# A change to a kernel

A Trainium2 kernel in raw Bass. Each change is traced through the code before it is run; then its result is given, and at the end why.

## The inputs

From the reference program:

~~~python
kernel_name = 'mk_recurrent_d1_jaxref_r8_36ad3b'
~~~

The reference program's inputs, by name, type and shape:

~~~text
L0_attn_X: float32 [2, 1024, 256]
L0_attn_S_n: float32 [2, 256]
L0_attn_W_Q: float32 [256, 256]
L0_attn_hh_b: float32 [256]
L0_attn_gn_weight: float32 [256]
L0_attn_gn_bias: float32 [256]
L0_ffn_Wr: float32 [32, 256]
L0_ffn_br: float32 [32]
L0_ffn_W1: float32 [32, 128, 256]
L0_ffn_W2: float32 [32, 256, 128]
L0_ffn_Ws1: float32 [256, 256]
L0_ffn_Ws2: float32 [256, 256]
~~~

## The kernel

This version passes the check below. Parts that the changes do not touch are left out, as marked.

~~~python
import numpy as np
import concourse.bass as bass
from concourse import mybir
from contextlib import ExitStack
ALU = mybir.AluOpType
ACT = mybir.ActivationFunctionType
AX = mybir.AxisListType
PE_ONLY = [mybir.EngineType.PE]
F32 = mybir.dt.float32
F16 = mybir.dt.float16
I32 = mybir.dt.int32
P = 128
B, T, D = 2, 1024, 256
KC = D // P
E, M = 32, 128
SH = 256
NS = SH // M
N = NS + E
G, EG = 8, E // 8
KG, K = 4, 6
NT = B * T // P
J = 4
NCH = NT // J
# ... lines 24 to 28 left out
DENSE = (4, 2, 0, 0)
BLOCKS = [c for c in range(NCH) if DENSE[c]]
dense_tiles = lambda c: range(c * J, c * J + DENSE[c])
routed_tiles = lambda c: range(c * J + DENSE[c], (c + 1) * J)
ROUTED = [j for c in range(NCH) for j in routed_tiles(c)]
NR = len(ROUTED)
ROUTED_CHUNKS = [c for c in range(NCH) if len(routed_tiles(c))]
seeds_of = lambda b: slice(E * sum(DENSE[c] for c in BLOCKS[:b]), E * sum(DENSE[c] for c in BLOCKS[:b + 1]))
experts_in = lambda c: J // DENSE[c]
first_routed = lambda c: sum(len(routed_tiles(i)) for i in range(c))
PAIRS = NT // 2
TILES = (K * P * NR + E * (P - 1)) // P
GROUPS = (TILES + J - 1) // J
tiles_of = lambda g: range(g * J, min((g + 1) * J, TILES))
# ... lines 43 to 47 left out
XRING = 8
TRING = 8
HP = 2
HRING = 4
YRING = 3
KRING = 12
# ... lines 54 to 60 stand in the diff
SCALE = 2.5
MARK = 4.0
NONE = -1.0
# ... lines 64 to 66 left out
def units():
    early = [("dense", BLOCKS[0], u) for u in range(NS)]
    early += [("shared", c, u) for c in ROUTED_CHUNKS for u in range(NS)]
    dense = [("dense", BLOCKS[0], u) for u in range(NS, N)]
    dense += [("dense", c, u) for c in BLOCKS[1:] for u in range(0, N, experts_in(c))]
    out, n = list(early), LEAD
# ... lines 73 to 79 stand in the diff
def build(nc, x, wts, wr, br, wq, hh_b, gn, cos, sin, consts, out, xtab, ytab, gtab):
    with ExitStack() as ctx:
        def sb(name, shape, dt=F32):
            return ctx.enter_context(nc.sbuf_tensor(name, shape, dt))
        def bank(name, shape, dt=F32):
            return ctx.enter_context(nc.psum_tensor(name, shape, dt))
        def sem(name):
            return ctx.enter_context(nc.semaphore(name))
# ... lines 88 to 102 left out
        ident = cst[:, 0:P]
        iota = cst[:, 2 * P:3 * P]
        row_id = cst[:, 3 * P:3 * P + NT]
# ... lines 106 to 108 left out
        iota6 = sb("iota6", [P, P, K], F16)
# ... lines 110 to 129 left out
        gseed = sb("gseed", [P, sum(DENSE) * E])
        gwork = sb("gwork", [P, sum(DENSE) * E])
# ... lines 132 to 163 left out
        slot = sb("slot", [P, NR, K], I32)
        slot_a = sb("slot_a", [P, NR, K], I32)
        slot_b = sb("slot_b", [P, NR, K], I32)
        fa = sb("fa", [P, NR, K], F16)
# ... lines 168 to 174 stand in the diff
        xt = xgt[:, XRING * 2 * D:(XRING + TRING) * 2 * D].rearrange("p (a h r) -> p a h r", h=2 * KC, r=P)
        hots = xgt[:, 0:2 * OHRING * P * K].rearrange("p (w s r k) -> p w s r k", w=2, k=K, r=P)
# ... lines 177 to 183 stand in the diff
        hlo = sb("hlo", [P, HRING, CH], F16)
        hp = bank("hp", [P, HP, CH])
        rot = bank("rot", [P, 3, 2, D])
# ... lines 187 to 190 left out
        flat_q = bp[:, :, :].rearrange("p a d -> p (a d)")
        flat_g = flat(0)
# ... lines 193 to 200 left out
        xg_landed = [sem(f"xg_landed{s}") for s in range(XRING)]
# ... lines 202 to 220 left out
        groot_ready = sem("groot_ready")
        gt_turned = sem("gt_turned")
        gt_ready = sem("gt_ready")
        prefix_ready = sem("prefix_ready")
        count_ready = sem("count_ready")
        nt_ready = sem("nt_ready")
        base_ready = sem("base_ready")
# ... lines 228 to 234 stand in the diff
        w_scaled = sem("w_scaled")
        wlo_pool = sem("wlo_pool")
        wlo_dve = sem("wlo_dve")
# ... lines 238 to 245 left out
        l2_done = sem("l2_done")
        shared_out = sem("shared_out")
        y_out = sem("y_out")
        y_act = sem("y_act")
# ... lines 250 to 254 left out
        hpre_ready = sem("hpre_ready")
# ... lines 256 to 264 left out
        UNITS, EARLY = units()
        NU = len(UNITS)
        unit_at = {u: k for k, u in enumerate(UNITS)}
        dense_at = [k for k, u in enumerate(UNITS) if u[0] == "dense" and u[2] >= NS]
        dense_no = {k: n for n, k in enumerate(dense_at)}
        def width(k):
            kind, i, u = UNITS[k]
            return P * (len(tiles_of(i)) if kind == "slots" else J if kind == "dense" else J - DENSE[i])
        pairs_of = lambda tiles: [tiles[h:h + 2] for h in range(0, len(tiles), 2)]
        leaves = {}
        for k, (kind, i, u) in enumerate(UNITS):
            if kind == "slots":
                leaves[k] = pairs_of(tiles_of(i))
            elif kind == "shared" and u == NS - 1:
                leaves[k] = pairs_of(routed_tiles(i))
        exits = [(k, h) for k in sorted(leaves) for h in range(len(leaves[k]))]
        exit_no = {kh: n for n, kh in enumerate(exits)}
        slot_exits = [kh for kh in exits if UNITS[kh[0]][0] == "slots"]
        store_no = {kh: v for v, kh in enumerate(slot_exits)}
        exit_by_act = lambda k, h: h == 1 and UNITS[k][1] % 2 == 1 and len(leaves[k]) > 1
        y_act_before = lambda v: sum(exit_by_act(*kh) for kh in slot_exits[:v])
        shared_bank = lambda h: 1 + h
        shared_no = {kh: v for v, kh in enumerate(kh for kh in exits if kh not in store_no)}
# ... lines 288 to 293 stand in the diff
        VAR_AT = lambda p: Q_AT(p) + 4
        ROOT_AT = lambda h: VAR_AT(HALF * h + HALF - 1) + 1
        NORM_AT = lambda p: ROOT_AT(p // HALF) + NEWTON + p % HALF
        TURN_AT = lambda p: BIAS_AT(PAIRS - 1) + 1 + 2 * p
        SM_AT = lambda p: TURN_AT(p) + 1
        WK_AT = lambda i: EARLY + LEAD + 3 + i
# ... lines 300 to 306 stand in the diff
            if j in ROUTED:
                whole = ADD_AT + K * (ROUTED.index(j) + 1) // 2
            else:
# ... lines 310 to 312 left out
        finish_at, after = {}, 0
# ... lines 314 to 323 left out
        by_act = lambda k: k < EARLY or UNITS[k][0] == "slots"
        act_relus = lambda k: sum(by_act(i) for i in range(k))
        PLACED = EARLY + NR // 2
        def wait_relu(engine, k):
            if by_act(k):
# ... lines 329 to 335 stand in the diff
                engine.wait_ge(lo_dve, dve_lows(k + 1))
            else:
                engine.wait_ge(lo_pool, k + 1 - dve_lows(k + 1))
        def wait_split(engine, s):
            if s < POOL_STEPS:
                engine.wait_ge(wlo_pool, s + 1)
            else:
                engine.wait_ge(wlo_dve, s - POOL_STEPS + 1)
        def wait_y(engine, v):
            if exit_by_act(*slot_exits[v]):
# ... lines 346 to 368 stand in the diff
                    engine.wait_ge(xt_copied, leaves[k][h][-1] + 1)
                else:
                    wait_y(engine, store_no[k, h])
        @block.sync
        def _(sp):
# ... lines 374 to 388 left out
            def load_gate(n):
                if n >= GRING:
                    wait_relu(sp, dense_at[n - GRING])
                kind, c, u = UNITS[dense_at[n]]
                w = P * DENSE[c]
                sp.dma_start(gate_bc[:, n % GRING, :].rearrange("p (u w) -> p u w", w=w),
                             gtab[BLOCKS.index(c), u - NS:u - NS + experts_in(c), 0:w].partition_broadcast(P))\
                  .then_inc(g_landed[n % GRING], 16)
            def store_y(k):
                for h, own in enumerate(leaves[k]):
                    v = store_no[k, h]
                    wait_y(sp, v)
                    sp.dma_start(ytab[own[0] * P:(own[-1] + 1) * P, :].rearrange("(a p) d -> p a d", p=P),
                                 ysb[:, v % YRING, 0:len(own), :]).then_inc(y_stored[v % YRING], 16)
            def load_again(c):
                sp.wait_ge(l1_done, LAST + 1)
# ... lines 405 to 408 left out
            W_LOADS = {EARLY: 10, EARLY + 1: 11, EARLY + 2: 12, EARLY + 3: 13, PLACED: 14, PLACED + 1: 15, PLACED + 2: 16}
# ... lines 410 to 419 left out
            def store_gates(b):
                sp.wait_ge(gt_ready, b + 1)
                sp.dma_start(gtab[b, :, 0:P * DENSE[BLOCKS[b]]], gt[:, 0:P * DENSE[BLOCKS[b]]]).then_inc(gt_stored, 16)
# ... lines 423 to 427 left out
            store_gates(0)
# ... lines 429 to 433 left out
            f = 0
            for k in range(EARLY, END + 1):
                if k in dense_no and dense_no[k] + GRING < len(dense_at):
# ... lines 437 to 447 stand in the diff
                if 3 <= k - LAST < 3 + NCH:
                    load_again(AGAIN[k - LAST - 3])
            assert f == NT
# ... lines 451 to 453 left out
        def _(pool):
# ... lines 455 to 463 left out
            def scale_w(s):
                pool.wait_ge(w_landed[s % WRING], 16 * (s // WRING + 1))
                flat_w = wst[:, s % WRING, :, :].rearrange("p u w -> p (u w)")
                nc.gpsimd.tensor_scalar(flat_w, flat_w, W_SCALE, None, ALU.mult).then_inc(w_scaled, 1)
# ... lines 468 to 470 left out
                    op = nc.gpsimd.tensor_tensor(wt[:, s * WSTEP + u, 1, :], wst[:, s % WRING, u, :],
                                                 wt[:, s * WSTEP + u, 0, :], ALU.subtract)
                op.then_inc(wlo_pool, 1)
# ... lines 474 to 481 stand in the diff
                    nc.gpsimd.tensor_tensor(t, r, own, ALU.mult)
                    pool.drain()
                    nc.gpsimd.tensor_tensor(t, t, r, ALU.mult)
                    pool.drain()
                    nc.gpsimd.tensor_scalar(t, t, -0.5, 1.5, ALU.mult, ALU.add)
# ... lines 487 to 494 stand in the diff
                                        hhi[:, k % HRING, 0:width(k)], ALU.subtract).then_inc(lo_pool, 1)
            nc.gpsimd.memset(power[:, :], -0.5)
# ... lines 497 to 508 left out
            gate_root(0)
            low_h(1)
            low_w(1)
            for s in range(2, POOL_STEPS):
# ... lines 513 to 525 stand in the diff
                                             bass.IndirectOffsetOnAxis(ids[:, a:a + 1], 0))\
                  .then_inc(xg_landed[a % XRING], 16)
            for s in range(YRING):
                pool.wait_ge(y_stored[s], 16 * len(range(s, len(slot_exits), YRING)))
            pool.wait_ge(wlo_dve, WSTEPS - POOL_STEPS)
            def gather_result(n):
                if n >= AHEAD:
                    pool.wait_ge(yk_used, n - AHEAD + 1)
                nc.gpsimd.indirect_dma_start(yk[:, n % KRING, :], None, ytab,
                                             bass.IndirectOffsetOnAxis(slot[:, n // K, n % K:n % K + 1], 0))\
                  .then_inc(yk_landed[n % KRING], 16)
            for n in range(NR * K):
                gather_result(n)
        @block.scalar
        def _(act):
            def normalise(c):
                act.wait_ge(rstd_ready, c + 1)
                for j in range(c * J, (c + 1) * J):
                    if j >= J:
                        act.wait_ge(xlo_ready, j - J + 1)
                    nc.scalar.activation(xn[:, j % J, :], xs[:, j, :], ACT.Identity, scale=rstd[:, j:j + 1],
# ... lines 547 to 550 left out
            def high_x(j):
                act.wait_ge(xn_ready, j + 1)
                nc.scalar.activation(xn16[:, j, 0, :], xn[:, j % J, :], ACT.Copy).then_inc(xhi_ready, 1)
            def copy_x(c):
                for i in (2 * c, 2 * c + 1):
                    act.wait_ge(xt_ready, i + 1)
                    own = xh[:, :, :, 2 * i * P:(2 * i + 2) * P].rearrange("p h k (t r) -> p t (h k) r", t=2)
                    nc.scalar.activation(own, turned(i % 2), ACT.Copy).then_inc(xh_ready, 1)
            def tanh_z(c):
# ... lines 560 to 562 left out
                nc.scalar.activation(th[:, c % 2, :, :].rearrange("p j e -> p (j e)"), flat_q[:, 0:J * E], ACT.Tanh,
                                     scale=0.5 / WR_SCALE).then_inc(th_ready, 1)
            def high_w(s):
                act.wait_ge(w_landed[s % WRING], 16 * (s // WRING + 1))
                if s < SCALED:
                    act.wait_ge(w_scaled, s + 1)
                    nc.scalar.activation(wt[:, s * WSTEP:(s + 1) * WSTEP, 0, :], wst[:, s % WRING, :, :], ACT.Copy)\
                      .then_inc(whi_ready, 1)
                elif s < POOL_STEPS:
                    nc.scalar.activation(wst[:, s % WRING, :, :], wst[:, s % WRING, :, :], ACT.Copy, scale=W_SCALE)
                    act.drain()
                    nc.scalar.activation(wt[:, s * WSTEP:(s + 1) * WSTEP, 0, :], wst[:, s % WRING, :, :], ACT.Copy)\
                      .then_inc(whi_ready, 1)
                else:
                    nc.scalar.activation(wt[:, s * WSTEP:(s + 1) * WSTEP, 0, :], wst[:, s % WRING, :, :], ACT.Copy,
                                         scale=W_SCALE).then_inc(whi_ready, 1)
            def copy_gates(b):
                n = DENSE[BLOCKS[b]]
                act.wait_ge(gt_turned, b + 1)
# ... lines 582 to 588 stand in the diff
                if k >= HP:
                    wait_lo(act, k - HP)
                nc.scalar.activation(hf[:, k % HP, 0:width(k)], hp[:, k % HP, 0:width(k)], ACT.Relu).then_inc(relu_act, 1)
            def square(k):
                gated = k in dense_no
                wait_relu(act, k)
                nc.scalar.activation(hf[:, k % HP, 0:width(k)], hf[:, k % HP, 0:width(k)], ACT.Square,
                                     scale=W_SCALE ** (-0.5 if gated else -1.0))
            def high(k):
                act.drain()
                nc.scalar.activation(hhi[:, k % HRING, 0:width(k)], hf[:, k % HP, 0:width(k)], ACT.Copy)\
                  .then_inc(hi_done, 1)
            def copy_slots(k, h):
                own = leaves[k][h]
                act.wait_ge(t_done, own[-1] + 1)
                if own[0] >= TRING:
                    act.wait_ge(l1_done, unit_at[("slots", (own[0] - TRING) // J, 0)] + 1)
                at = own[0] % TRING
                nc.scalar.activation(xt[:, at:at + len(own), :, :], turned(bank_of["turn", k, h])[:, 0:len(own), :, :], ACT.Copy)\
                  .then_inc(xt_copied, len(own))
            def leave_shared(k):
                for h, own in enumerate(leaves[k]):
                    act.wait_ge(l2_done, exit_no[k, h] + 1)
                    nc.scalar.activation(acc[:, own[0]:own[-1] + 1, :], rot[:, shared_bank(h), 0:len(own), :], ACT.Copy,
                                         scale=1.0 / W_SCALE).then_inc(shared_out, 1)
            def leave_slots(k, h):
                own, v = leaves[k][h], store_no[k, h]
                act.wait_ge(l2_done, exit_no[k, h] + 1)
                if v >= YRING:
                    act.wait_ge(y_stored[v % YRING], 16 * (v // YRING))
                nc.scalar.activation(ysb[:, v % YRING, 0:len(own), :], rot[:, bank_of["leave", k, h], 0:len(own), :], ACT.Copy).then_inc(y_act, 1)
            def leave_sum(c):
                for h, own in enumerate(pairs_of(dense_tiles(c))):
                    act.wait_ge(sum_done, BLOCKS.index(c) + 1)
                    nc.scalar.activation(acc[:, own[0]:own[-1] + 1, :], dp[:, h, 0:len(own), :], ACT.Copy,
                                         scale=1.0 / W_SCALE).then_inc(sum_out, 1)
            def silu_sum(j):
                f = FINISH.index(j)
                if j in ROUTED:
                    act.wait_ge(yk_used, K * (ROUTED.index(j) + 1))
# ... lines 629 to 634 left out
            nc.scalar.activation(id16[:, :], ident, ACT.Copy)
            nc.scalar.activation(brhi[:, :], br_sb[:, :], ACT.Copy, scale=WR_SCALE)
            nc.scalar.activation(wrhi[:, :, :], wr_sb[:, :, :], ACT.Copy, scale=WR_SCALE).then_inc(consts_ready, 1)
            nc.scalar.activation(tri16[:, :], cst[:, P:2 * P], ACT.Copy)
            nc.scalar.activation(incl16[:, :], cst[0:E, 3 * P + NT:3 * P + NT + E], ACT.Copy)
            nc.scalar.activation(iota6[:, :, :], iota.unsqueeze(2).broadcast_to([P, P, K]), ACT.Copy).then_inc(consts_ready, 1)
# ... lines 641 to 661 left out
            for k in range(2, EARLY):
                early(k)
                if k - 2 in leaves:
                    leave_shared(k - 2)
                if k == 3:
                    copy_gates(0)
                high_w(k)
# ... lines 669 to 675 stand in the diff
                    if by_act(k):
                        relu(k)
                        act.drain()
                    square(k)
                if k + 2 < NU and UNITS[k + 2][0] == "slots":
# ... lines 681 to 683 left out
                if k - 2 in leaves and UNITS[k - 2][0] == "shared":
                    leave_shared(k - 2)
                if k < WRING + POOL_STEPS:
# ... lines 687 to 698 stand in the diff
                for p in pairs_at(k, MEAN_AT):
                    act.wait_ge(hd_ready, p + 1)
                    nc.scalar.activation(hh[:, :, :], hd_of(p), ACT.Square).then_inc(hsq_ready, 1)
                for p in pairs_at(k, SM_AT):
                    act.wait_ge(st_ready, p + 1)
                    for ch in range(KC):
                        op = nc.scalar.activation(sm[:, p // J * 2 * J + ch * J + p % J, :],
                                                  bp[:, ch, :], ACT.Identity,
                                                  scale=gn_sb[:, ch:ch + 1], bias=gn_sb[:, 2 + ch:3 + ch])
                    op.then_inc(sm_ready, 1)
                for c in BLOCKS:
# ... lines 710 to 714 left out
        def _(pe):
            def transpose_x(i):
                if i >= 2:
                    pe.wait_ge(xh_ready, i - 1)
                for q in range(2):
                    j = 2 * i + q
                    pe.wait_ge(xlo_ready, j + 1)
                    for half in range(2):
                        for kc in range(KC):
                            mm = nc.tensor.transpose(turned(i % 2)[:, q, half * KC + kc, :],
                                                     xn16[:, j, half, kc * P:(kc + 1) * P], id16[:, :])
                mm.then_inc(xt_ready, 1)
            def router(c):
# ... lines 728 to 730 left out
                for q in range(J):
                    o = flat_q[:, q * E:(q + 1) * E]
                    own = by_quad(xh)[:, :, :, c, :, q]
                    nc.tensor.matmul(o, ones16[0:1, :], brhi[:, :], start=True, stop=False)
                    nc.tensor.matmul(o, ones16[0:1, :], brlo[:, :], start=False, stop=False)
                    for kc in range(KC):
                        nc.tensor.matmul(o, own[:, 0, kc, :], wrlo[:, kc, :], start=False, stop=False)
                        nc.tensor.matmul(o, own[:, 1, kc, :], wrhi[:, kc, :], start=False, stop=False)
                        mm = nc.tensor.matmul(o, own[:, 0, kc, :], wrhi[:, kc, :], start=False, stop=(kc == KC - 1))
                mm.then_inc(logits_ready, 1)
# ... lines 741 to 750 stand in the diff
                pe.wait_ge(selm_ready, ROUTED_CHUNKS.index(c) + 1)
                nc.tensor.matmul(prefix[:, n0 * E:n1 * E], tri16[:, :], selm[:, n0:n1, :].rearrange("p j e -> p (j e)"),
                                 start=True, stop=False, skip_group_check=True)
                for i in range(n1 - 1):
                    first = max(i + 1, n0)
                    mm = nc.tensor.matmul(prefix[:, first * E:n1 * E], ones16[:, :],
                                          selm[:, i, :].unsqueeze(1).broadcast_to([P, n1 - first, E]),
                                          start=False, stop=(i == n1 - 2), skip_group_check=True)
                mm.then_inc(prefix_ready, 1)
            def count():
                pe.wait_ge(th_ready, NCH)
                for i in range(NR):
                    mm = nc.tensor.matmul(flat_q[0:E, 0:1], selm[:, i, :], ones16[:, 0:1], start=(i == 0), stop=(i == NR - 1))
                mm.then_inc(count_ready, 1)
            def bases():
                pe.wait_ge(nt_ready, 1)
                nc.tensor.matmul(flat_q[:, P:P + E], ntf[:, :], tri16[0:E, 0:E], start=True, stop=True, skip_group_check=True)
                nc.tensor.matmul(flat_q[0:E, 2 * P:2 * P + 1], incl16[:, :], ntf[:, 0:1], start=True, stop=True,
                                 skip_group_check=True).then_inc(base_ready, 1)
            def experts():
                pe.wait_ge(gt_ready, 1)
                pe.wait_ge(step_ready, 1)
                nc.tensor.matmul(flat_g[0:1, 0:P], ones16[0:E, 0:1], step_sb[:, :], start=True, stop=True,
# ... lines 774 to 782 stand in the diff
            weights = wt[:, :, :, :].rearrange("p n h w -> p (n h w)")
            W2 = D
            LO = WCOLS
            at = {}
            def turn_slots(k, h):
                own = leaves[k][h]
                wait_bank(pe, "turn", k, h)
                for q, a in enumerate(own):
                    pe.wait_ge(xg_landed[a % XRING], 16 * (a // XRING + 1))
                    for half in range(2):
                        for kc in range(KC):
                            mm = nc.tensor.transpose(turned(bank_of["turn", k, h])[:, q, half * KC + kc, :],
                                                     xg[:, a % XRING, half, kc * P:(kc + 1) * P], id16[:, :])
                    mm.then_inc(t_done, 1)
            def first(k):
                kind, i, u = UNITS[k]
                if k >= HP:
                    wait_relu(pe, k - HP)
                if kind == "slots":
                    if i == 0:
                        pe.wait_ge(eoff_ready, 1)
                        pe.wait_ge(wlo_dve, WSTEPS - POOL_STEPS)
                    tiles = tiles_of(i)
                    at[k] = nc.values_load_multi_w_load_instructions(
                        eoff[0:1, tiles[0]:tiles[0] + len(tiles)], engines=PE_ONLY, min_val=NS * WOFF,
                        max_val=(N - 1) * WOFF,
                        skip_runtime_bounds_check_because="the vector engine holds it between these")[1]
                    for q, a in enumerate(tiles):
                        pe.wait_ge(xt_copied, a + 1)
                        o = hp[:, k % HP, q * P:(q + 1) * P]
                        for kc in range(KC):
# ... lines 814 to 817 left out
                            mm = nc.tensor.matmul(o, lo, xt[:, a % TRING, kc, :], start=False, stop=(kc == KC - 1))
                else:
                    wait_split(pe, u // WSTEP)
                    own = slice(0, DENSE[i]) if kind == "dense" else slice(DENSE[i], J)
                    experts = range(u, u + (experts_in(i) if kind == "dense" else 1))
                    w = width(k) // len(experts)
                    for n, e in enumerate(experts):
                        o = hp[:, k % HP, n * w:(n + 1) * w]
                        for kc in range(KC):
                            hi, lo = wt[:, e, 0, kc * M:(kc + 1) * M], wt[:, e, 1, kc * M:(kc + 1) * M]
                            xhi, xlo = by_quad(xh)[:, 0, kc, i, :, own], by_quad(xh)[:, 1, kc, i, :, own]
                            nc.tensor.matmul(o, hi, xhi, start=(kc == 0), stop=False)
                            nc.tensor.matmul(o, hi, xlo, start=False, stop=False)
                            mm = nc.tensor.matmul(o, lo, xhi, start=False, stop=(kc == KC - 1))
                mm.then_inc(l1_done, 1)
            def second_slots(k, h):
                own = leaves[k][h]
                wait_lo(pe, k)
                wait_bank(pe, "leave", k, h)
                for q, a in enumerate(own):
                    o = rot[:, bank_of["leave", k, h], q, :]
                    s = a - tiles_of(UNITS[k][1])[0]
                    cols = slice(s * P, (s + 1) * P)
                    hi = weights[:, bass.ds(at[k][s] + W2, D)]
                    lo = weights[:, bass.ds(at[k][s] + (LO + W2), D)]
                    nc.tensor.matmul(o, hhi[:, k % HRING, cols], hi, start=True, stop=False, skip_group_check=True)
                    nc.tensor.matmul(o, hlo[:, k % HRING, cols], hi, start=False, stop=False, skip_group_check=True)
                    mm = nc.tensor.matmul(o, hhi[:, k % HRING, cols], lo, start=False, stop=True, skip_group_check=True)
                mm.then_inc(l2_done, 1)
            def second_shared(k):
                wait_lo(pe, k)
                n = J - DENSE[UNITS[k][1]]
                for h, own in enumerate(leaves[k]):
                    before = [v for (i, b), v in shared_no.items() if b == h and v < shared_no[k, h]]
                    if before:
                        pe.wait_ge(shared_out, before[-1] + 1)
                    elif h == 1:
                        pe.wait_ge(eoff_ready, 1)
                    for q in range(len(own)):
                        o = rot[:, shared_bank(h), q, :]
                        for u in range(NS):
# ... lines 859 to 863 left out
                            mm = nc.tensor.matmul(o, hhi[:, s, hcols], lo, start=False, stop=(u == NS - 1),
                                                  skip_group_check=True)
                    mm.then_inc(l2_done, 1)
            def second_dense(k):
                kind, c, u = UNITS[k]
                wait_lo(pe, k)
                if u == 0 and c != BLOCKS[0]:
                    pe.wait_ge(sum_out, sum(1 for i, h in sums if i < c))
                w = P * DENSE[c]
                for n in range(experts_in(c)):
                    e = u + n
                    hi, lo = wt[:, e, 0, W2:W2 + D], wt[:, e, 1, W2:W2 + D]
                    for q in range(DENSE[c]):
                        o = dp[:, q // 2, q % 2, :]
                        hcols = slice(n * w + q, (n + 1) * w, DENSE[c])
# ... lines 879 to 881 left out
                        mm = nc.tensor.matmul(o, hhi[:, k % HRING, hcols], lo, start=False, stop=(e == N - 1),
                                              skip_group_check=True)
                if k == last_of[c]:
                    mm.then_inc(sum_done, 1)
            def queries(p):
                if p == 0:
# ... lines 888 to 893 stand in the diff
                    for kc in range(KC):
                        hi, lo = xh[:, 0, kc, cols], xh[:, 1, kc, cols]
                        nc.tensor.matmul(o, hi, wqhi[:, kc, :], start=(kc == 0), stop=False, skip_group_check=True)
                        nc.tensor.matmul(o, hi, wqlo[:, kc, :], start=False, stop=False, skip_group_check=True)
                        mm = nc.tensor.matmul(o, lo, wqhi[:, kc, :], start=False, stop=(kc == KC - 1),
                                              skip_group_check=True)
                mm.then_inc(q_ready, 1)
            def turn_branch(p):
# ... lines 902 to 904 left out
                else:
                    pe.wait_ge(hpre_ready, PAIRS)
                for ch in range(KC):
                    for half in range(2):
                        mm = nc.tensor.transpose(bp[:, ch, half * P:(half + 1) * P], hd_of(p)[:, half, ch * P:(ch + 1) * P], ident)
                mm.then_inc(st_ready, 1)
# ... lines 911 to 918 left out
            for k in range(2, NU + 3):
# ... lines 920 to 928 left out
                if k == 6:
                    bases()
                if k == 7:
# ... lines 932 to 938 stand in the diff
                    turn_slots(k + 1, 1)
                if 2 <= k < NU:
                    first(k)
                before = UNITS[k - 2][0] if 2 <= k < NU + 2 else ""
                if k >= 3 and UNITS[k - 3][0] == "dense":
# ... lines 944 to 955 stand in the diff
                    turn_branch(p)
        @block.vector
        def _(dve):
            def spread(c):
# ... lines 960 to 968 left out
                nc.vector.tensor_scalar(vare[:, cols], mv[:, cols, 1], 1e-5, None, ALU.add).then_inc(var_ready, 1)
            def shifts(c):
                cols = slice(c * J, (c + 1) * J)
                dve.wait_ge(root_ready, c + 1)
                nc.vector.scalar_tensor_tensor(shift[:, cols], mv[:, cols, 0], -1.0, rstd[:, cols], ALU.mult, ALU.mult)\
                  .then_inc(rstd_ready, 1)
            def pick(c):
                dve.wait_ge(th_ready, c + 1)
                dve.drain()
                nc.vector.tensor_scalar(ss[:, :, :], th[:, c % 2, :, :], 0.5, 0.5, ALU.mult, ALU.add)
                dve.drain()
                s4 = ss[:, :, :].rearrange("p j (g e) -> p (j g) e", e=EG)
                nc.vector.tensor_tensor(pr[:, :, 0:3], s4[:, :, 0:3], s4[:, :, 1:4], ALU.add)
                nc.vector.tensor_tensor(pr[:, :, 3:5], s4[:, :, 0:2], s4[:, :, 2:4], ALU.add)
                nc.vector.tensor_tensor(pr[:, :, 5:6], s4[:, :, 0:1], s4[:, :, 3:4], ALU.add)
# ... lines 984 to 997 left out
                nc.vector.tensor_tensor(by_group(masked), by_group(ss),
                                        gmask[:, :, :].unsqueeze(3).broadcast_to([P, J, G, EG]), ALU.mult)
# ... lines 1000 to 1003 left out
                nc.vector.memset(top_e[:, :, K:8], NONE)
# ... lines 1005 to 1008 left out
                if c in ROUTED_CHUNKS:
                    nc.vector.tensor_scalar(selm[:, first_routed(c):first_routed(c + 1), :], emark[:, DENSE[c]:J, 0:E],
                                            MARK, None, ALU.is_ge).then_inc(selm_ready, 1)
                nc.vector.scalar_tensor_tensor(gate[:, c * J:(c + 1) * J, :], emark[:, :, 0:E], MARK, ss[:, :, :],
                                               ALU.is_ge, ALU.mult).then_inc(picked, 1)
            def weigh(c):
                own = gate[:, c * J:(c + 1) * J, :]
# ... lines 1016 to 1024 left out
                if c in BLOCKS:
# ... lines 1026 to 1030 left out
                    nc.vector.tensor_scalar(gseed[:, cols].bitcast(I32), gwork[:, cols].bitcast(I32), -1.0, float(MAGIC),
                                            ALU.mult, ALU.add).then_inc(gate_ready, 1)
# ... lines 1033 to 1055 left out
            def add_bias(p):
# ... lines 1057 to 1061 left out
                nc.vector.scalar_tensor_tensor(hpre[:, :, ROPE:D], bp[:, :, ROPE:D], 0.0, bias(ROPE, D),
                                               ALU.max, ALU.add).then_inc(hpre_ready, 1)
            def group_mean(p):
# ... lines 1065 to 1069 left out
                nc.vector.scalar_tensor_tensor(grouped(hd_of(p)), per_group(gmean), -1.0 / GW, grouped(hh),
                                               ALU.mult, ALU.add).then_inc(hd_ready, 1)
# ... lines 1072 to 1074 left out
            def group_root(step):
# ... lines 1076 to 1082 left out
                else:
# ... lines 1084 to 1087 left out
                    nc.vector.scalar_tensor_tensor(grstd, gnewt, 1.5, grstd, ALU.add, ALU.mult)
            def group_norm(p):
                dve.drain()
                nc.vector.tensor_tensor(grouped(hd_of(p)), grouped(hd_of(p)), per_group(grstd[:, of_pair(p)]), ALU.mult)\
                  .then_inc(hnorm_ready, 1)
            def slot_gates(i):
                n = min(2, NR - i)
                j = ROUTED[i]
                e = eq[:, 0:n, :, :]
                nc.vector.tensor_tensor(e, dest[:, i:i + n, :].unsqueeze(2).broadcast_to([P, n, K, E]),
                                        top_s[:, i:i + n, 0:K].unsqueeze(3).broadcast_to([P, n, K, E]), ALU.is_equal)
                dve.drain()
                nc.vector.tensor_tensor(e, e, gate[:, j:j + n, :].unsqueeze(2).broadcast_to([P, n, K, E]), ALU.mult)
                dve.drain()
                nc.vector.tensor_reduce(wk[:, i:i + n, :], e, AX.X, ALU.add)
            def relu(k):
# ... lines 1104 to 1107 left out
                if k in dense_no:
                    n = dense_no[k]
                    dve.wait_ge(g_landed[n % GRING], 16 * (n // GRING + 1))
                    op = nc.vector.scalar_tensor_tensor(o, z, 0.0, gate_bc[:, n % GRING, :], ALU.max, ALU.mult)
# ... lines 1112 to 1114 left out
            def low(k):
                dve.wait_ge(hi_done, k + 1)
                nc.vector.scalar_tensor_tensor(hlo[:, k % HRING, 0:width(k)], hf[:, k % HP, 0:width(k)], 1.0,
                                               hhi[:, k % HRING, 0:width(k)], ALU.mult, ALU.subtract).then_inc(lo_dve, 1)
            def leave_slots(k, h):
                own, v = leaves[k][h], store_no[k, h]
                dve.wait_ge(l2_done, exit_no[k, h] + 1)
                if v >= YRING:
                    dve.wait_ge(y_stored[v % YRING], 16 * (v // YRING))
                elif v == 0:
                    dve.wait_ge(wlo_pool, POOL_STEPS)
                nc.vector.tensor_copy(ysb[:, v % YRING, 0:len(own), :], rot[:, bank_of["leave", k, h], 0:len(own), :]).then_inc(y_out, 1)
            def add(n):
                j = ROUTED[n // K]
# ... lines 1129 to 1131 left out
                nc.vector.scalar_tensor_tensor(acc[:, j, :], yk[:, n % KRING, :], wk[:, n // K, n % K:n % K + 1],
                                               acc[:, j, :], ALU.mult, ALU.add).then_inc(yk_used, 1)
                dve.drain()
            def finish(j):
# ... lines 1136 to 1138 left out
                nc.vector.tensor_tensor(acc[:, j, :], tz[:, f % 2, :], sm[:, j, :], ALU.mult)
                dve.drain()
                dve.wait_ge(x_again[j // J], 16)
                nc.vector.tensor_tensor(xb[:, j, :], acc[:, j, :], xb[:, j, :], ALU.add).then_inc(rows_ready, 1)
            def one_hot(i):
# ... lines 1144 to 1156 stand in the diff
            nc.vector.scalar_tensor_tensor(brlo[:, :], br_sb[:, :], WR_SCALE, brhi[:, :], ALU.mult, ALU.subtract)
            nc.vector.scalar_tensor_tensor(wrlo[:, :, :], wr_sb[:, :, :], WR_SCALE, wrhi[:, :, :],
                                           ALU.mult, ALU.subtract).then_inc(split_ready, 1)
# ... lines 1160 to 1165 left out
            for c in range(NCH):
                pick(c)
                if c == BLOCKS[0]:
                    weigh(c)
            dve.wait_ge(count_ready, 1)
            nc.vector.tensor_scalar(cnt[:, :], flat_q[0:E, 0:1], float(P - 1), None, ALU.add)
# ... lines 1172 to 1174 left out
            nc.vector.tensor_copy(ntf[:, :], cnt[:, :].broadcast_to([E, P])).then_inc(nt_ready, 1)
            for c in BLOCKS[1:]:
                weigh(c)
            dve.wait_ge(base_ready, 1)
            nc.vector.tensor_copy(incl[:, :], flat_q[0:E, 2 * P:2 * P + 1])
            nc.vector.tensor_copy(base_sb[:, :], flat_q[:, P:P + E])
# ... lines 1181 to 1183 left out
            nc.vector.scalar_tensor_tensor(dest[:, :, :], base_sb[:, :].unsqueeze(1).broadcast_to([P, NR, E]), float(P),
                                           prefix[:, 0:NR * E].rearrange("p (j e) -> p j e", e=E), ALU.mult, ALU.add)
            dve.drain()
            nc.vector.scalar_tensor_tensor(dest[:, :, :], dest[:, :, :], 1.0, selm[:, :, :], ALU.add, ALU.mult)
# ... lines 1188 to 1191 left out
            nc.vector.tensor_scalar(slot[:, :, :], top_s[:, :, 0:K], -1.0, None, ALU.add)
# ... lines 1193 to 1196 left out
            nc.vector.tensor_copy(fa[:, :, :], slot_a[:, :, :])
            nc.vector.tensor_copy(fb[:, :, :], slot_b[:, :, :])
            dve.wait_ge(eid_ready, 1)
            nc.vector.tensor_scalar(eoff[:, :], flat_g[0:1, 0:P], float(E - 1), float(WOFF), ALU.min, ALU.mult)
            dve.drain()
            nc.vector.tensor_scalar(eoff[:, :], eoff[:, :], float(NS * WOFF), None, ALU.add).then_inc(eoff_ready, 1)
            dve.wait_ge(consts_ready, 2)
            for i in range(NR):
                one_hot(i)
# ... lines 1206 to 1214 stand in the diff
                                           ALU.mult, ALU.subtract).then_inc(wqlo_ready, 1)
# ... lines 1216 to 1227 stand in the diff
                for c in ROUTED_CHUNKS:
                    if c not in BLOCKS and k == PLACED + 5 + c:
                        weigh(c)
# ... lines 1231 to 1248 left out
                for n in range(adds_by(k - 1), adds_by(k)):
                    add(n)
# ... lines 1251 to 1294 left out
~~~

## The check

Each version is built for the chip and then run in the instruction-level simulator with its race detector on. The run must end, and the outputs must be finite and agree with the reference within bounds. A version can fail by a data race, a semaphore race, a deadlock, NaN or inf, wrong values, a read of memory that it has not written, or a refusal by the build. The simulator fills memory that was never written with NaN and refuses most reads of bytes that still belong to an earlier tile.

## Change 1, to the kernel above

~~~diff
--- before.py
+++ after.py
@@ -54,7 +54,7 @@
 AHEAD = 5
 OHRING = 4
 GRING = 3
-LEAD = 12
+LEAD = 10
 W_SCALE = 64.0
 WQ_SCALE = 256.0
 WR_SCALE = 64.0
@@ -73,7 +73,7 @@
     out += dense[:LEAD]
     for g in range(GROUPS):
         out.append(("slots", g, 0))
-        if g % 3:
+        if g % 3 and g < GROUPS - 4:
             out.append(dense[n])
             n += 1
     return out + dense[n:], len(early)
@@ -168,7 +168,8 @@
         fb = sb("fb", [P, NR, K], F16)
         ids = sb("ids", [P, P], I32)
         eq = sb("eq", [P, 2, K, E])
-        root = eq[:, 0, 0:J, :]
+        root_of = lambda b: gwork[:, seeds_of(b)].rearrange("p (j e) -> p j e", e=E)
+        gates_bank = lambda b: flat_g if b == 0 else flat_q
         wk = sb("wk", [P, NR, K])
         xgt = sb("xgt", [P, (XRING + TRING) * 2 * D], F16)
         xg = xgt[:, 0:XRING * 2 * D].rearrange("p (a h d) -> p a h d", h=2, d=D)
@@ -177,7 +178,7 @@
         wq_sb = xgt[:, 2 * OHRING * P * K:2 * OHRING * P * K + 2 * KC * D].bitcast(F32).rearrange("p (k d) -> p k d", d=D)
         spare = xgt[:, 2 * OHRING * P * K + 2 * KC * D:2 * OHRING * P * K + 2 * KC * D + 2 * P].bitcast(F32)
         xb = xgt[:, :].bitcast(F32).rearrange("p (j d) -> p j d", d=D)
-        one_a = hots[:, 0]
+        one_a = hots[:, 0, :, 0:TILES]
         one_b = hots[:, 1]
         hf = sb("hf", [P, HP, CH])
         hhi = sb("hhi", [P, HRING, CH], F16)
@@ -228,7 +229,9 @@
         step_ready = sem("step_ready")
         eid_ready = sem("eid_ready")
         eoff_ready = sem("eoff_ready")
-        one_ready = sem("one_ready")
+        tile_ready = sem("tile_ready")
+        place_ready = sem("place_ready")
+        row_ready = sem("row_ready")
         one_used = sem("one_used")
         ids_ready = sem("ids_ready")
         whi_ready = sem("whi_ready")
@@ -288,6 +291,8 @@
         sums = [(c, h) for c in BLOCKS for h in range(len(pairs_of(dense_tiles(c))))]
         last_of = {c: unit_at[("dense", c, N - experts_in(c))] for c in BLOCKS}
         Q_AT = lambda p: EARLY + LEAD - 1 + 3 * p
+        GATES_PAIR = 3
+        GATES_AT = Q_AT(GATES_PAIR)
         ROT_AT = lambda p: Q_AT(p) + 1
         BIAS_AT = lambda p: Q_AT(p) + 2
         MEAN_AT = lambda p: Q_AT(p) + 3
@@ -300,7 +305,7 @@
         assert SM_AT(PAIRS - 1) < NU and ROOT_AT(0) + NEWTON - 1 <= VAR_AT(HALF)
         assert all(TURN_AT(p) > NORM_AT(p) for p in range(PAIRS))
         LAST = unit_at[("slots", GROUPS - 1, 0)]
-        ADD_AT = LAST + 6
+        ADD_AT = LAST + 5
         adds_by = lambda k: max(0, min(NR * K, 2 * (k - ADD_AT + 1)))
         def sums_at(j):
             pair = j // (2 * J) * J + j % J
@@ -329,7 +334,7 @@
                 engine.wait_ge(relu_act, act_relus(k + 1))
             else:
                 engine.wait_ge(relu_dve, k + 1 - act_relus(k + 1))
-        low_by_dve = lambda k: k >= PLACED
+        low_by_dve = lambda k: k >= PLACED - 1
         dve_lows = lambda k: sum(low_by_dve(i) for i in range(k))
         def wait_lo(engine, k):
             if low_by_dve(k):
@@ -346,23 +351,24 @@
                 engine.wait_ge(y_act, y_act_before(v + 1))
             else:
                 engine.wait_ge(y_out, v + 1 - y_act_before(v + 1))
+        left_at = lambda i: i + (1 if i == LAST else 2)
+        leaving = lambda k: [i for i in (k - 2, k - 1) if i in leaves and UNITS[i][0] == "slots" and left_at(i) == k]
         uses = []
         for k in range(NU + 2):
             if k + 1 in leaves and UNITS[k + 1][0] == "slots" and len(leaves[k + 1]) > 1:
                 uses.append(("turn", k + 1, 1))
-            if k - 2 in leaves and UNITS[k - 2][0] == "slots":
-                uses.append(("leave", k - 2, 0))
+            uses += [("leave", i, 0) for i in leaving(k) if i != LAST]
             if k + 2 in leaves and UNITS[k + 2][0] == "slots":
                 uses.append(("turn", k + 2, 0))
-            if k - 2 in leaves and UNITS[k - 2][0] == "slots" and len(leaves[k - 2]) > 1:
-                uses.append(("leave", k - 2, 1))
+            uses += [("leave", i, h) for i in leaving(k) for h in range(i != LAST, len(leaves[i]))]
         use_no = {use: n for n, use in enumerate(uses)}
         bank_of = {use: n % 3 for n, use in enumerate(uses)}
         def wait_bank(engine, *use):
             n = use_no[use]
             if n < 3:
                 engine.wait_ge(shared_out, len(shared_no))
-                engine.wait_ge(gt_ready, len(BLOCKS))
+                engine.wait_ge(gt_ready, 1)
+                engine.wait_ge(eoff_ready, 1)
             else:
                 what, k, h = uses[n - 3]
                 if what == "turn":
@@ -437,11 +443,12 @@
                     load_gate(dense_no[k] + GRING)
                 if k in W_LOADS:
                     load_w(W_LOADS[k])
-                if k == PLACED:
-                    store_gates(1)
+                if k == GATES_AT + 1:
+                    for b in range(1, len(BLOCKS)):
+                        store_gates(b)
                     sp.wait_ge(gt_stored, 16 * len(BLOCKS))
-                if k - 2 in leaves and UNITS[k - 2][0] == "slots":
-                    store_y(k - 2)
+                for i in leaving(k):
+                    store_y(i)
                 for j in finishing(k - 2):
                     store_out(f)
                     f += 1
@@ -474,8 +481,6 @@
             def gate_root(b):
                 c = BLOCKS[b]
                 pool.wait_ge(gate_ready, b + 1)
-                if b > 0:
-                    pool.wait_ge(gt_turned, b)
                 own = gate[:, c * J:c * J + DENSE[c], :].rearrange("p j e -> p (j e)")
                 r, t = gseed[:, seeds_of(b)], gwork[:, seeds_of(b)]
                 for _ in range(NEWTON):
@@ -487,8 +492,7 @@
                     pool.drain()
                     nc.gpsimd.tensor_tensor(r, r, t, ALU.mult)
                     pool.drain()
-                nc.gpsimd.tensor_tensor(root[:, 0:DENSE[c], :].rearrange("p j e -> p (j e)"), own, r, ALU.mult)\
-                  .then_inc(groot_ready, 1)
+                nc.gpsimd.tensor_tensor(t, own, r, ALU.mult).then_inc(groot_ready, 1)
             def low_h(k):
                 pool.wait_ge(hi_done, k + 1)
                 nc.gpsimd.tensor_tensor(hlo[:, k % HRING, 0:width(k)], hf[:, k % HP, 0:width(k)],
@@ -513,13 +517,14 @@
                 low_h(s)
                 low_w(s)
             low_h(EARLY)
-            for b in range(1, len(BLOCKS)):
-                gate_root(b)
-            for k in range(EARLY + 1, PLACED):
+            for k in range(EARLY + 1, PLACED - 1):
                 low_h(k)
             pool.wait_ge(ids_ready, 1)
             pool.wait_ge(xtab_stored, 16 * len(ROUTED_CHUNKS))
             for a in range(TILES):
+                if a == XRING + J:
+                    for b in range(1, len(BLOCKS)):
+                        gate_root(b)
                 if a >= XRING:
                     pool.wait_ge(t_done, a - XRING + 1)
                 nc.gpsimd.indirect_dma_start(xg[:, a % XRING, :, :].rearrange("p h d -> p (h d)"), None, xtab,
@@ -582,7 +587,7 @@
                 if b > 0:
                     act.wait_ge(gt_stored, 16 * b)
                 nc.scalar.activation(gt[:, 0:n * P].rearrange("e (r j) -> e j r", j=n),
-                                     flat_g[0:E, 0:n * P].rearrange("e (j r) -> e j r", j=n), ACT.Copy)\
+                                     gates_bank(b)[0:E, 0:n * P].rearrange("e (j r) -> e j r", j=n), ACT.Copy)\
                   .then_inc(gt_ready, 1)
             def relu(k):
                 act.wait_ge(l1_done, k + 1)
@@ -669,7 +674,14 @@
                 if k == 6:
                     act.wait_ge(branch_landed, 16 * 5)
                     nc.scalar.activation(wqhi[:, :, :], wq_sb[:, :, :], ACT.Copy, scale=WQ_SCALE).then_inc(wq_ready, 1)
+            def rows_at(i):
+                act.wait_ge(tile_ready, i + 1)
+                nc.scalar.activation(one_a[:, i % OHRING], one_a[:, i % OHRING], ACT.Copy,
+                                     scale=row_id[:, ROUTED[i]:ROUTED[i] + 1]).then_inc(row_ready, 1)
             for k in range(EARLY, END):
+                if k < PLACED:
+                    for i in range(2 * (k - EARLY), 2 * (k - EARLY) + 2):
+                        rows_at(i)
                 if k + 1 < NU and UNITS[k + 1][0] == "slots" and len(leaves[k + 1]) > 1:
                     copy_slots(k + 1, 1)
                 if k < NU:
@@ -687,12 +699,12 @@
                     high_w(k)
                 elif k - 1 < WSTEPS and k > WRING + POOL_STEPS:
                     high_w(k - 1)
-                if k == PLACED - 1:
+                if k == GATES_AT:
                     for b in range(1, len(BLOCKS)):
                         copy_gates(b)
-                slots_before = k - 2 in leaves and UNITS[k - 2][0] == "slots"
-                if slots_before and exit_by_act(k - 2, 1):
-                    leave_slots(k - 2, 1)
+                for i in leaving(k):
+                    if exit_by_act(i, 1):
+                        leave_slots(i, 1)
                 for p in pairs_at(k, BIAS_AT):
                     act.wait_ge(hpre_ready, p + 1)
                     nc.scalar.activation(hh[:, :, :], hpre[:, :, :], ACT.Tanh, scale=1.0 / WQ_SCALE).then_inc(hh_ready, 1)
@@ -741,10 +753,9 @@
             def turn_gates(b):
                 pe.wait_ge(groot_ready, b + 1)
                 if b > 0:
-                    pe.wait_ge(eoff_ready, 1)
-                    pe.wait_ge(gt_ready, b)
+                    pe.wait_ge(hpre_ready, GATES_PAIR)
                 for q in range(DENSE[BLOCKS[b]]):
-                    mm = nc.tensor.transpose(flat_g[0:E, q * P:(q + 1) * P], root[:, q, :], ident)
+                    mm = nc.tensor.transpose(gates_bank(b)[0:E, q * P:(q + 1) * P], root_of(b)[:, q, :], ident)
                 mm.then_inc(gt_turned, 1)
             def count_before(c):
                 n0, n1 = first_routed(c), first_routed(c + 1)
@@ -774,9 +785,10 @@
                                  skip_group_check=True).then_inc(eid_ready, 1)
             def place(tiles):
                 for i in tiles:
-                    pe.wait_ge(one_ready, i + 1)
+                    pe.wait_ge(place_ready, i + 1)
+                    pe.wait_ge(row_ready, i + 1)
                     for k in range(K):
-                        mm = nc.tensor.matmul(flat_q[:, 0:P], one_b[:, i % OHRING, :, k], one_a[:, i % OHRING, :, k],
+                        mm = nc.tensor.matmul(flat_q[:, 0:TILES], one_b[:, i % OHRING, :, k], one_a[:, i % OHRING, :, k],
                                               start=(i == 0 and k == 0), stop=(i == NR - 1 and k == K - 1),
                                               skip_group_check=True)
                     mm.then_inc(one_used, 1)
@@ -888,6 +900,8 @@
                     pe.wait_ge(wqlo_ready, 1)
                 else:
                     pe.wait_ge(hpre_ready, p)
+                if p == GATES_PAIR:
+                    pe.wait_ge(gt_ready, len(BLOCKS))
                 for half in range(2):
                     o = bp[:, half, :]
                     cols = slice((2 * p + half) * P, (2 * p + half + 1) * P)
@@ -932,7 +946,7 @@
                     experts()
                 if EARLY < k <= PLACED:
                     place(range(2 * (k - EARLY - 1), 2 * (k - EARLY)))
-                if k == PLACED - 1:
+                if k == GATES_AT:
                     for b in range(1, len(BLOCKS)):
                         turn_gates(b)
                 if k + 1 < NU and UNITS[k + 1][0] == "slots" and len(leaves[k + 1]) > 1:
@@ -944,12 +958,14 @@
                     second_dense(k - 3)
                 if before == "shared" and k - 2 in leaves:
                     second_shared(k - 2)
-                if before == "slots":
-                    second_slots(k - 2, 0)
+                for i in leaving(k):
+                    if i != LAST:
+                        second_slots(i, 0)
                 if k + 2 < NU and UNITS[k + 2][0] == "slots":
                     turn_slots(k + 2, 0)
-                if before == "slots" and len(leaves[k - 2]) > 1:
-                    second_slots(k - 2, 1)
+                for i in leaving(k):
+                    for h in range(i != LAST, len(leaves[i])):
+                        second_slots(i, h)
                 for p in pairs_at(k, Q_AT):
                     queries(p)
                 for p in pairs_at(k, TURN_AT):
@@ -1144,13 +1160,10 @@
                 if i >= OHRING:
                     dve.wait_ge(one_used, i - OHRING + 1)
                 s = i % OHRING
-                nc.vector.tensor_tensor(one_a[:, s], iota6[:, :, :], fa[:, i, :].unsqueeze(1).broadcast_to([P, P, K]),
-                                        ALU.is_equal)
+                nc.vector.tensor_tensor(one_a[:, s], iota6[:, 0:TILES, :], fa[:, i, :].unsqueeze(1).broadcast_to([P, TILES, K]),
+                                        ALU.is_equal).then_inc(tile_ready, 1)
                 nc.vector.tensor_tensor(one_b[:, s], iota6[:, :, :], fb[:, i, :].unsqueeze(1).broadcast_to([P, P, K]),
-                                        ALU.is_equal)
-                dve.drain()
-                nc.vector.tensor_scalar(one_a[:, s], one_a[:, s], row_id[:, ROUTED[i]:ROUTED[i] + 1], None, ALU.mult)\
-                  .then_inc(one_ready, 1)
+                                        ALU.is_equal).then_inc(place_ready, 1)
             spread(0)
             shifts(0)
             dve.wait_ge(consts_ready, 1)
@@ -1206,9 +1219,9 @@
                 if i % 2 == 1:
                     relu(EARLY + i // 2)
             dve.wait_ge(one_used, NR)
-            nc.vector.tensor_scalar(spare[:, :], flat_q[:, 0:P], 0.0, row_id[:, ROUTED[-1]:ROUTED[-1] + 1], ALU.is_equal, ALU.mult)
+            nc.vector.tensor_scalar(spare[:, 0:TILES], flat_q[:, 0:TILES], 0.0, row_id[:, ROUTED[-1]:ROUTED[-1] + 1], ALU.is_equal, ALU.mult)
             dve.drain()
-            nc.vector.scalar_tensor_tensor(ids[:, :], flat_q[:, 0:P], -1.0, spare[:, :], ALU.add, ALU.add).then_inc(ids_ready, 1)
+            nc.vector.scalar_tensor_tensor(ids[:, 0:TILES], flat_q[:, 0:TILES], -1.0, spare[:, 0:TILES], ALU.add, ALU.add).then_inc(ids_ready, 1)
             dve.wait_ge(wq_ready, 1)
             nc.vector.tensor_scalar(hbs[:, :], hbs[:, :], WQ_SCALE, None, ALU.mult)
             nc.vector.scalar_tensor_tensor(wqlo[:, :, :], wq_sb[:, :, :], WQ_SCALE, wqhi[:, :, :],
@@ -1216,12 +1229,15 @@
             for k in range(PLACED, END):
                 if k < NU and not by_act(k):
                     relu(k)
-                if k - 2 in leaves and UNITS[k - 2][0] == "slots":
-                    leave_slots(k - 2, 0)
+                for i in leaving(k):
+                    if i != LAST:
+                        leave_slots(i, 0)
                 if k - 1 < NU and low_by_dve(k - 1):
                     low(k - 1)
-                if k - 2 in leaves and UNITS[k - 2][0] == "slots" and len(leaves[k - 2]) > 1 and not exit_by_act(k - 2, 1):
-                    leave_slots(k - 2, 1)
+                for i in leaving(k):
+                    for h in range(i != LAST, len(leaves[i])):
+                        if not exit_by_act(i, h):
+                            leave_slots(i, h)
                 for s in range(POOL_STEPS, WSTEPS):
                     if k == PLACED + ((s - POOL_STEPS) // 2 if s < WRING + POOL_STEPS else s - POOL_STEPS - 3):
                         low_w(s)
~~~

### Trace

1. Hunks in order.
- LEAD 12→10; dense units are no longer interleaved for the last four groups.
- `root` moves from `eq` to `gwork`; `gates_bank(b)` picks `flat_g` or `flat_q`.
- `one_a` is cut to TILES columns; `one_ready` becomes `tile_ready`, `place_ready`, `row_ready`.
- GATES_PAIR and GATES_AT are new; ADD_AT is LAST+5; `low_by_dve` starts at PLACED-1.
- `left_at`/`leaving` make group LAST leave one unit after its own; `uses` and `wait_bank` follow.
- SP moves `store_gates(1)` and uses `leaving`.
- Pool's `gate_root(1)` moves into the gather loop at a == XRING+J, its `gt_turned` wait goes, and it writes `t`.
- ACT gains `rows_at`; `copy_gates(1)` moves to GATES_AT.
- PE: `turn_gates`, `place`, `queries`, `second_slots`. DVE: `one_hot`, `ids`, leave order.

2. Numbers. NR = 0+2+4+4 = 10, BLOCKS = [0,1], EARLY = 2+3*2 = 8, PLACED = 13. TILES = (7680+4064)//128 = 91 and GROUPS = 23. The dense list has 32+17 = 49 units, ten of them at 8..17. Slots start at 18 and 19; twelve dense units are interleaved. Slots 18..22 stand at 48..52, so LAST = 52, NU = 80. Q_AT(p) = 17+3p, GATES_AT = 26, SM_AT(7) = 41+14+1 = 56 < 80, so that assertion holds.

3. One-hot chain. DVE writes `one_a[:, s]` and increments `tile_ready`; ACT waits `tile_ready, i + 1`, scales in place, increments `row_ready`; PE waits `place_ready` and `row_ready`, then increments `one_used`. Trip 0: ACT k=8, PE k=9. Trip 4: DVE waits one_used 1 before slot 0 is rewritten, which follows ACT's write through row_ready. Trip 9: DVE waits one_used 6 (PE k=11), ACT scales at k=12, PE places at k=13. The rewrite is closed by `dve.wait_ge(one_used, i - OHRING + 1)`.

4. Can ACT's new block at k=8 form a cycle? It needs DVE past `eoff`, which needs PE's `experts()` at k=7, which needs `gt_ready` 1 from `copy_gates(0)` at ACT k=3. PE's second_shared(5), whose h=1 waits `eoff_ready`, follows experts() in the same trip. leave_shared(7) is at ACT k=9, after rows_at(1). At k=12 ACT waits tile_ready 10; one_hot(9) wants place(5) from PE k=11, which wants row_ready 6 from ACT k=10. No printed wait points back.

5. Operands. `one_a` is F16 in SBUF, and the scale `row_id[:, j:j+1]` is a [P,1] F32 column. The Trainium skill (ScalarE: Activation LUTs) allows scale as a per-partition pointer operand. The instruction has the same F16 output rounding as the removed multiply. The matmul writes 91 columns, and `spare` and `ids` use 0:TILES; the gathers read `ids[:, a:a + 1]` with a < 91, so no unwritten column is reached.

6. Low ownership. Pool does low_h up to 11; DVE starts its loop at k=13 with relu(13), then low(12). relu(13) needs only lo 11 if its left-out wait follows ACT's `wait_lo(k - HP)`; relu(14) comes after low(12). Units 0..11 on Pool and 12 onward on DVE match `dve_lows`.

7. Does starting slots at 18 starve the weights? first(18) waits `wlo_dve, WSTEPS - POOL_STEPS`. Pool calls low_h for range(2, POOL_STEPS) and then low_h(EARLY); a contiguous count makes POOL_STEPS 8. Steps number 17, two units each. DVE's low_w(16) is at k = 13+16-8-3 = 18. Before it in that trip stand only low(17) (dense, relu'd at DVE k=17) and no leave. ACT's high_w(16) is at k=17, after copy_slots(19,0), whose turn PE issues at k=17. All this precedes first(18), though with no trip to spare: one unit later, low(18) would wait on first(18). Where ACT calls high(k) is left out; the printed `high(k)` needs only square(17). The suspicion of a cycle finds no support.

8. xt over `wq_sb`. wq_sb sits at elements 6144..7168 of xgt, xt tiles 4 and 5. copy_slots(19,0) writes them at ACT k=17. That copy waits t_done of a turn issued after first(17), which waits relu(15) on DVE, issued after wqlo on that strict FIFO. Ordered by `wait_relu(pe, k - HP)`.

9. Gates for block 1. Pool computes `t` in gwork columns of b=1 after gather 11; that gather wants t_done 4, reached by turns at PE k=16, 17. PE at k=26 waits groot_ready 2 and hpre_ready 3, so pair 2's bp reads (DVE k=24 and 25) are over. ACT copies at k=26 after relu(26) and copy_slots(28,0); PE issues first(26) and turn_slots(28,0) before queries(3), which waits `gt_ready, len(BLOCKS)`. So PE waits ACT, and the PE work that ACT waits on is all earlier. bp is protected both ways.
- SP stores at k=27; the first block-1 load is load_gate(32) at k=60. `gt` itself is protected by `act.wait_ge(gt_stored, 16 * b)`.
- The lost wait on gt_turned protected the shared `root`; gwork has disjoint columns per block. gate(1) is not rewritten by weigh(2) or weigh(3).

10. Bank 0. Before the first slot use, `wait_bank` has shared_out, gt_ready 1 and eoff_ready 1: that covers the copy of block 0's gates and DVE's read of the experts row. Block 1 no longer uses this bank, so waiting for one gt_ready suffices.

11. Consecutive slots. At k=50, uses are T(51,1), L(48,0), T(52,0), L(48,1), and PE issues them in that order. Their n-3 partners are L(47..49 trip) or turns copied already: L(48,1) meets T(51,1), copied at the start of ACT k=50. T(52,0) meets L(47's trip), i.e. the previous trip's h=1 leave if present, on DVE or ACT k=49. No partner lies ahead. PE registers held in `at` grow from eight to twelve; the Trainium skill gives no limit.

12. The tail. leaving(53) = [51, 52]. PE: (51,0), (51,1), (52,0), (52,1); l2_done order equals exit_no order. DVE: relu(53), leave(51,0), low(52), leave(52,0), leave(52,1); ACT leaves (51,1). (52,0) reuses the bank of (50,1), (52,1) that of (51,0), both emptied before low(52) or earlier. Store numbers are 42..45: (52,1) waits ysb slot 0's store of 42, which SP issues before waiting on 43. load_gate(25) in SP k=53 needs relu(53), DVE's first act. It all drains.

13. Adds. ADD_AT = 57; DVE's add waits on Pool's gathers, which wait on all y_stored from SP k=53. WK_AT(6) = 27 comes after weigh(3) at k=21. The yk declaration and END are left out, so aliasing there is not judged.

14. Weighing. No fault was found. The riskiest new access is block 1's gate transpose into bp between queries(2) and queries(3), closed by `pe.wait_ge(hpre_ready, GATES_PAIR)` before and `pe.wait_ge(gt_ready, len(BLOCKS))` after. The remaining doubt is the exact weight deadline at unit 18 and hidden lines. The forecast is that the check passes.

Verdict before the run: it passes the check (chance of passing: 77 in 100).

### Result

The version passed the check. It also gave the right result on a Trainium2 chip.

## Why change 1 passed

A near version failed with a data race:

~~~text
PsumBankConflict: PSUM bank conflict (core 0): Activation READ(rot) and the earlier PE WRITE(rot) both use PSUM bank 2, partitions 0-31, and nothing orders them: the earlier instruction is PE instruction #2123 and engine Activation is only synchronized with PE instructions through #2117.
Prior Instruction I-7912 :  PE Matmult out=[dt.float32@rot_set+256:[[1536, 128], [1, 256]]] in=[dt.float16@wt_set:R[PE_tmp_7910][[34816, 128], [1, 256]], dt.float16@hhi_set+1920:[[2048, 128], [1, 128]]] start_tensor_calc=False stop_tensor_calc=True tile_size=(128, 128) tile_position=(0, 0)  update:S[l2_done]++1
[cut]
~~~

From that version to this one:

~~~diff
--- before.py
+++ after.py
@@ -358,8 +358,8 @@
             if k + 1 in leaves and UNITS[k + 1][0] == "slots" and len(leaves[k + 1]) > 1:
                 uses.append(("turn", k + 1, 1))
-            uses += [("leave", i, 0) for i in leaving(k)]
+            uses += [("leave", i, 0) for i in leaving(k) if i != LAST]
             if k + 2 in leaves and UNITS[k + 2][0] == "slots":
                 uses.append(("turn", k + 2, 0))
-            uses += [("leave", i, 1) for i in leaving(k) if len(leaves[i]) > 1]
+            uses += [("leave", i, h) for i in leaving(k) for h in range(i != LAST, len(leaves[i]))]
         use_no = {use: n for n, use in enumerate(uses)}
         bank_of = {use: n % 3 for n, use in enumerate(uses)}
@@ -960,10 +960,11 @@
                     second_shared(k - 2)
                 for i in leaving(k):
-                    second_slots(i, 0)
+                    if i != LAST:
+                        second_slots(i, 0)
                 if k + 2 < NU and UNITS[k + 2][0] == "slots":
                     turn_slots(k + 2, 0)
                 for i in leaving(k):
-                    if len(leaves[i]) > 1:
-                        second_slots(i, 1)
+                    for h in range(i != LAST, len(leaves[i])):
+                        second_slots(i, h)
                 for p in pairs_at(k, Q_AT):
                     queries(p)
@@ -1235,8 +1236,7 @@
                     low(k - 1)
                 for i in leaving(k):
-                    if i == LAST:
-                        leave_slots(i, 0)
-                    if len(leaves[i]) > 1 and not exit_by_act(i, 1):
-                        leave_slots(i, 1)
+                    for h in range(i != LAST, len(leaves[i])):
+                        if not exit_by_act(i, h):
+                            leave_slots(i, h)
                 for s in range(POOL_STEPS, WSTEPS):
                     if k == PLACED + ((s - POOL_STEPS) // 2 if s < WRING + POOL_STEPS else s - POOL_STEPS - 3):
~~~

The easiest place to break was trip k=53, where `leaving(53)` is [51, 52] and two groups leave at once. `l2_done` is one counter. Readers wait for `exit_no[k, h] + 1`, and `exits` is numbered (51,0), (51,1), (52,0), (52,1). A count names a leaf only if PE issues the leaves in that order. This rule comes from the code, and the message agrees with it.

The near version issued `second_slots(i, 0)` for both groups first: (51,0), (52,0), (51,1), (52,1). Five shared exits plus 43 make `exit_no[51, 1]` 48, so ACT waits for 49, and (52,0) supplied the 49th increment. ACT's `leave_slots(51, 1)` could then read rot while (51,1) was still being written. In the message `hhi_set+1920` is 3·512+384, which is unit 51's ring slot and its fourth tile. #2123 is the last of six matmuls, and #2117 is the matmul just before them, likely the last of (52,0).

Here `if i != LAST` and `for h in range(i != LAST, len(leaves[i])):` make PE finish 51 before 52, and `uses` follows the same order, so the bank rotation matches. Block 1's gates in bp are held by `pe.wait_ge(hpre_ready, GATES_PAIR)` and `pe.wait_ge(gt_ready, len(BLOCKS))`.

The trace in hindsight. The deciding step is 12: it writes PE's order out as (51,0), (51,1), (52,0), (52,1) and finds "l2_done order equals exit_no order", exactly what the near version lacked. Step 14 ranked the gate transpose as riskier instead.

Step 11 is false in "T(52,0) meets L(47's trip)": unit 47 is dense, trip 49 has only T(50,1) and T(51,0), and three uses before T(52,0) stands T(51,0), copied at ACT k=49. The closure survives.

Steps 6 and 7 rested on left-out lines (relu's wait, POOL_STEPS, WSTEPS, where `high(k)` is called), and 13 on the unseen yk and END. The simulator pass settles those doubts for the simulator; the chip result was also right.

To carry over. When a change makes two units leave in one trip while readers wait on a single shared completion counter, write out the producer's issue order and compare it with the numbering the waits use. Do the same for the rotation that assigns PSUM banks.
